# A change to a kernel

A Trainium2 kernel in raw Bass. Each change is traced through the code before it is run; then its result is given, and at the end why.

## The inputs

From the reference program:

~~~python
kernel_name = 'mk_gnn_resnorm_d4_gnn_r16_31a1ea'
~~~

The reference program's inputs, by name, type and shape:

~~~text
x: float32 [3125, 64]
src: int32 [103125]
dst: int32 [103125]
edge_attr_16: float32 [103125, 16]
edge_type_16: int32 [103125]
edge_type_4: int32 [103125]
edge_weight1: float32 [103125, 1]
L0_gnn_We: float32 [16, 64]
L0_gnn_be: float32 [64]
L0_gnn_W1: float32 [64, 64]
L0_gnn_b1: float32 [64]
L0_gnn_W2: float32 [64, 64]
L0_gnn_b2: float32 [64]
L1_gnn_We1: float32 [64, 128]
L1_gnn_as_e1: float32 [8, 16]
L1_gnn_ad_e1: float32 [8, 16]
L1_gnn_b_e1: float32 [128]
L1_gnn_bn1_g: float32 [128]
L1_gnn_bn1_b: float32 [128]
L1_gnn_We2: float32 [128, 256]
L1_gnn_as_e2: float32 [8, 32]
L1_gnn_ad_e2: float32 [8, 32]
L1_gnn_b_e2: float32 [32]
L1_gnn_Wd1: float32 [32, 128]
L1_gnn_as_d1: float32 [8, 16]
L1_gnn_ad_d1: float32 [8, 16]
L1_gnn_b_d1: float32 [128]
L1_gnn_bn2_g: float32 [128]
L1_gnn_bn2_b: float32 [128]
L1_gnn_Wd2: float32 [128, 512]
L1_gnn_as_d2: float32 [8, 64]
L1_gnn_ad_d2: float32 [8, 64]
L1_gnn_b_d2: float32 [64]
L2_gnn_W: float32 [4, 64, 64]
L2_gnn_b: float32 [4, 64]
L2_gnn_w_ih: float32 [192, 64]
L2_gnn_w_hh: float32 [192, 64]
L2_gnn_b_ih: float32 [192]
L2_gnn_b_hh: float32 [192]
L3_gnn_weight: float32 [16, 64, 64]
~~~

## The kernel

This version passes the check below. Parts that the changes do not touch are left out, as marked.

~~~python
from contextlib import ExitStack
import concourse.bass as bass
from concourse import mybir
ALU = mybir.AluOpType
ACT = mybir.ActivationFunctionType
AX = mybir.AxisListType.X
F32 = mybir.dt.float32
I32 = mybir.dt.int32
BF16 = mybir.dt.bfloat16
N, E, D = 3125, 103125, 64
NB = 25
NP = NB * 128
ACW = NP + 128
NS = 31
HALF = 50
NT = 806
NTP = 812
SP, SL = 116, 896
K = 13
# ... lines 20 to 24 left out
SW = 128 * NS
KG = 16
GR = [(c, min(KG, NT - c)) for c in range(0, NT, KG)]
NGR = len(GR)
SPL = 4064
class Sig:
    def __init__(self, sem, step=1):
        self.sem, self.step, self.sent, self.taken = sem, step, 0, 0
    def one(self):
        self.sent += self.step
        return self.sem, self.step
    def now(self):
        return self.sem, self.sent
    def next(self):
        self.taken += self.step
        return self.sem, self.taken
def build(nc, I, out):
    with ExitStack() as ctx:
        ctx.enter_context(nc.allow_non_contiguous_dma(reason="bias columns"))
        v, a, t, g, s = nc.vector, nc.scalar, nc.tensor, nc.gpsimd, nc.sync
        def sb(name, shape, dt=F32):
            return ctx.enter_context(nc.sbuf_tensor(name, shape, dt))
        def sig(name):
            return Sig(ctx.enter_context(nc.semaphore(name)))
        def dsig(name):
            return Sig(ctx.enter_context(nc.semaphore(name)), 16)
        def dram(name, shape, dt=F32):
            return nc.dram_tensor(name, shape, dt).ap()
        ps = [ctx.enter_context(nc.psum_tensor(f"ps{i}", [128, 512], F32)) for i in range(8)]
        V, A, T = sig("dve_done"), sig("act_done"), sig("pe_done")
        t2v, t2a, a2v = sig("pe_for_dve"), sig("pe_for_act"), sig("act_for_dve")
        const = sig("pool_consts")
        ident = sb("ident", [128, 128])
# ... lines 58 to 63 left out
        dst0 = sb("dst0", [128, 7], I32)
# ... lines 65 to 67 left out
        xT = pool[:, 0:NP]
        wl = pool[:, NP:NP + 1600]
        arena = pool[:, NP + 1600:NP + 1600 + 18716]
        ACC = sb("ACC", [128, 5 * SPL])
        acc4 = ACC[:, 0:4 * ACW].rearrange("p (i n) -> p i n", i=4)
# ... lines 73 to 96 stand in the diff
        brow = arena[0:1, 2000:2000 + NT]
        cb = arena[0:SP, 3000:3016]
        ws = arena[0:SP, 8000:8000 + SL]
# ... lines 100 to 124 left out
        mark = {}
# ... lines 126 to 136 left out
        def vector_scan(dst, src, back, init):
# ... lines 138 to 141 left out
            else:
                v.tensor_tensor_scan(out=dst, data0=ns[:, :], data1=src, initial=init,
# ... lines 144 to 150 stand in the diff
            v.wait_ge(*t2v.next())
            v.tensor_copy(er, ps[5][0:1, 0:SP]).then_inc(*V.one())
            v.memset(cr[:, SP - 1:SP] if back else cr[:, 0:1], 0.0).then_inc(*V.one())
# ... lines 154 to 293 left out
        def sync_multiplicity(gi):
# ... lines 295 to 302 left out
            if gi % 2 == 0:
                s.dma_start(cnt4[gi // 2][:, 0:2 * HALF * 128].rearrange("p (r c) -> p r c", r=8),
                            zero.unsqueeze(1).to_broadcast([128, 8, 1600])).then_inc(*filled.one())
        def tensor_prep():
            t.wait_ge(*const.now())
            t.wait_ge(*mark["brow"])
            for i, (lo, hi) in enumerate(HALVES):
                mm = t.matmul(ps[i][:, 0:hi - lo], ones[0:1, 0:128], brow[:, lo:hi], start=True, stop=True)
            mm.then_inc(*t2v.one())
            t.wait_ge(*mark["cb"])
# ... lines 313 to 319 stand in the diff
                t.wait_ge(*mark["carried", back])
                t.transpose(ps[6][0:SP, 0:1], cr, ident[0:1, 0:1]).then_inc(*t2v.one())
            t.wait_ge(*mark["ws"])
            for c0, m in ((0, 4), (4, 3)):
                for c in range(c0, c0 + m):
                    mm = t.transpose(ps[c0 // 4][:, SP * (c - c0):SP * (c - c0) + SP],
# ... lines 326 to 362 left out
        def vector_add_windows(gi, FA, o, added):
            regs = vector_windows(gi)
            for c, (k0, m) in enumerate(CHUNKS):
                bk = (NC_ * gi + c) % 6
                v.wait_ge(o["mm"].sem, NC_ * gi + c + 1)
                for i in range(m):
# ... lines 369 to 372 left out
                    add = v.tensor_tensor(out=win, in0=win, in1=ps[bk][0:FA, 128 * i:128 * i + 128], op=ALU.add)
# ... lines 374 to 378 left out
                    g.wait_ge(o["mm"].sem, NC_ * (gi - 1))
# ... lines 380 to 387 left out
                v.wait_ge(o["mm"].sem, NC_ * (gi - 1))
# ... lines 389 to 514 left out
                    a.wait_ge(o_l0["mm"].sem, NC_ * (gi - 1))
                a.wait_ge(*mark["l0_pre", gi])
                a.activation(mb[b][:, :, 0:64], gb0[b], ACT.Relu).then_inc(*o_l0["msg"].one())
        def tensor_l0():
            t.wait_ge(*w0.now())
            for gi in range(NG):
# ... lines 521 to 524 left out
                for k in range(K):
                    mm = t.matmul(ps[6 + k // 8][:, 64 * (k % 8):64 * (k % 8) + 64], ea[b][:, 128 * k:128 * k + 128],
                                  We, start=True, stop=True)
                mm.then_inc(*eam.one())
                t.wait_ge(o_l0["oh"].sem, gi + 1)
# ... lines 530 to 547 left out
        def gpsimd_l0():
            g.wait_ge(*lists.now())
            g.wait_ge(*mark["l0_ready"])
            gpsimd_gather(I["x"], srcT, gb0, arrived_l0, o_l0)
        vector_l0()
        scalar_l0()
# ... lines 554 to 559 stand in the diff
            v.wait_ge(*V.now())
# ... lines 561 to 565 left out
            v.wait_ge(*t2v.next())
# ... lines 567 to 593 left out
        def tensor_l0_end():
            t.wait_ge(*mark["cum"])
            for b in range(NB):
                mm = t.matmul(ps[7][:, b:b + 1], cum[:, 128 * b:128 * b + 128], onz[:, 0:1], start=True, stop=True)
# ... lines 598 to 604 left out
            for j, b0 in enumerate(range(0, NB, 8)):
                nb = min(8, NB - b0)
                if j >= 2:
                    t.wait_ge(*mark["mlp", j - 2])
                for b in range(b0, b0 + nb):
                    o = ps[2 + j % 2][:, D * (b - b0):D * (b - b0) + D]
                    t.matmul(o, xT[0:D, 128 * b:128 * b + 128], W2, start=True, stop=False)
                    mm = t.matmul(o, ones[0:1, 0:128], b2, start=False, stop=True)
                mm.then_inc(*t2v.one())
        vector_l0_end()
# ... lines 615 to 630 stand in the diff
        A5 = ACC[:, :].rearrange("p (i n) -> p i n", i=5)
        CHS = [(c, min(512, SW - c)) for c in range(0, SW, 512)]
        nsum = pool[:, 16300:16300 + ACW]
        def scatter_counts(c0, c1):
            for c in range(c0, c1):
                g.indirect_dma_start(
                    out=cnt_d, out_offset=bass.IndirectOffsetOnAxis(ap=cidx[:, c:c + 1], axis=0),
                    in_=cval[:, c:c + 1], in_offset=None).then_inc(*counted.one())
# ... lines 639 to 678 left out
        def vector_slot_nodes():
# ... lines 680 to 682 left out
            v.tensor_tensor(out=relS[:, 0:NS], in0=relS[:, 0:NS], in1=ps[6][:, 0:NS], op=ALU.subtract).then_inc(*V.one())
            v.wait_ge(*V.now())
        def tensor_slot_nodes():
            t.wait_ge(*tile_out.now())
            for b in range(NS):
                t.matmul(ps[7][:, b:b + 1], nrow[:, 128 * b:128 * b + 128], onec[0:1, 0:1], start=True, stop=True)
# ... lines 689 to 706 stand in the diff
            ini_d = dram(name + "_ini", (896, 8))
            sdt_d = edge_d.rearrange("(e q) h -> e (q h)", e=128)
            layer = "abcd".index(name)
            tm0, to0, tq0 = tile_mm.sent, tile_oh.sent, tile_out.sent
# ... lines 711 to 739 stand in the diff
                    v.tensor_tensor(out=pr, in0=w, in1=vec[0:kin, :], op=ALU.mult).then_inc(*V.one())
                    v.wait_ge(*V.now())
                    v.tensor_reduce(out=wa[:, 8 * k:8 * k + 8], in_=pr.rearrange("p (h c) -> p h c", h=8),
# ... lines 743 to 794 stand in the diff
                g.wait_ge(*mark["scores"])
# ... lines 796 to 822 stand in the diff
            half_no, before = {}, 0
            for gi in range(NGR):
                for c, n in halves(gi):
                    half_no[c] = before
                    before += 1
# ... lines 828 to 834 stand in the diff
            def vector_edge_scores(gi):
                b, (c, n) = gi % 2, GR[gi]
                k = c % RT
                v.wait_ge(gat_g[gi % 3].sem, g0[gi % 3] + 16 * sum(GR[x][1] for x in range(gi % 3, gi + 1, 3)))
                v.tensor_copy(sc[:, b, 0:8 * n].rearrange("p (k h) -> p k h", h=8),
                              gbr[:, k:k + n, 0:8]).then_inc(*packed.one())
            def vector_edge_logits(gi):
                b, (c, n) = gi % 2, GR[gi]
                r = 8 * n
                e, sg = et[0:r, b, :], seg[0:r, b, :]
                v.wait_ge(lists_g[b].sem, l0[b] + 32 * (gi // 2 + 1))
                v.wait_ge(eT.sem, et0 + gi + 1)
                v.tensor_tensor_scan(out=e, data0=sg[:, 0:128], data1=ps[7][0:r, 128:256], initial=iniT[0:r, gi:gi + 1],
                                     op0=ALU.add, op1=ALU.max).then_inc(*V.one())
                v.wait_ge(*V.now())
                v.tensor_tensor(out=e, in0=e, in1=ps[7][0:r, 0:128], op=ALU.add).then_inc(*V.one())
                v.wait_ge(*V.now())
                v.scalar_tensor_tensor(out=e, in0=e, scalar=0.2, in1=e, op0=ALU.mult, op1=ALU.max).then_inc(*V.one())
                v.wait_ge(*V.now())
                v.tensor_tensor_scan(out=fw[0:r, :], data0=sg[:, 0:128], data1=e, initial=-BIG, op0=ALU.add,
                                     op1=ALU.max).then_inc(*V.one())
                v.wait_ge(*V.now())
                v.tensor_tensor_scan(out=rv(ml[0:r, :]), data0=rv(sg[:, 1:129]), data1=rv(fw[0:r, :]), initial=-BIG,
                                     op0=ALU.add, op1=ALU.max).then_inc(*V.one())
                v.wait_ge(*V.now())
# ... lines 860 to 888 stand in the diff
                b, (c, n) = gi % 2, GR[gi]
# ... lines 890 to 910 stand in the diff
                for gi in range(NGR):
                    c, n = GR[gi]
                    _, regs = nc.values_load_multi_w_load_instructions(
                        dstT[0:1, c:c + n], engines=[mybir.EngineType.Activation], min_val=0, max_val=N,
# ... lines 915 to 926 stand in the diff
                t.transpose(ps[7][0:8 * n, 0:128], sc[:, b, 0:8 * n], ident[:, :]).then_inc(*eT.one())
            def tensor_turn_back(gi):
# ... lines 929 to 983 stand in the diff
                for gi in range(NGR):
                    b, (c, n) = gi % 2, GR[gi]
                    if gi >= 2:
                        s.wait_ge(logit.sem, lg0 + gi - 1)
                    s.dma_start(seg[:, b, :], seg_d[gi, :, :]).then_inc(*lists_g[b].one())
                    s.dma_start(sdl[:, b, 0:8 * n], sdt_d[:, 8 * c:8 * (c + n)]).then_inc(*lists_g[b].one())
# ... lines 990 to 1000 left out
            gpsimd_pass()
# ... lines 1002 to 1009 stand in the diff
                s.wait_ge(*wready.now())
                s.wait_ge(*slot_out.now())
                for j, o in ((1, negS), (0, conS), (2, lastS)):
# ... lines 1013 to 1020 stand in the diff
                v.tensor_tensor_scan(out=top, data0=negS[:, 0:SW], data1=m_, initial=-BIG, op0=ALU.add,
# ... lines 1022 to 1026 left out
                v.tensor_tensor(out=m_, in0=m_, in1=tops, op=ALU.subtract).then_inc(*V.one())
# ... lines 1028 to 1045 left out
            def scalar_shares():
                a.wait_ge(*mark["slot_x"])
                a.activation(Z[1][0:8, 0:SW], m_, ACT.Exp).then_inc(*a2v.one())
            def blocks(j):
                return range(4 * j, min(4 * j + 4, NS)) if 0 <= j < len(CHS) else ()
            def vector_merge():
                if layer == 0:
                    vector_slot_nodes()
                v.wait_ge(*V.now())
# ... lines 1055 to 1064 stand in the diff
                            v.wait_ge(slot_mm.sem, smm0 + b - 1)
                        v.tensor_tensor(out=shot[b % 2], in0=iota[:, :], in1=relS[:, b:b + 1].to_broadcast([128, 128]),
# ... lines 1067 to 1071 left out
            def vector_slot_add(b):
# ... lines 1073 to 1080 left out
                win = nsum[0:nout, bass.ds(held["regs"][b % 16], 128)]
# ... lines 1082 to 1095 left out
            def tensor_merge_slots():
                if layer == 0:
                    tensor_slot_nodes()
                t.wait_ge(*mark["shares"])
# ... lines 1100 to 1118 stand in the diff
                tensor_node(NS - 1)
            def vector_mean():
                if dst is not None:
                    v.wait_ge(gat_b.sem, b0_ + 16)
                    v.wait_ge(*slot_add.now())
# ... lines 1124 to 1146 stand in the diff
                v.wait_ge(*V.now())
                v.tensor_reduce(out=part, in_=x.rearrange("p (b n) -> p b n", b=25), axis=AX,
                                op=ALU.add).then_inc(*V.one())
                v.wait_ge(*V.now())
                v.tensor_reduce(out=p[:, 3:4], in_=part, axis=AX, op=ALU.add).then_inc(*V.one())
                v.wait_ge(*V.now())
                v.tensor_scalar(p[:, 3:4], p[:, 3:4], 1.0 / N, None, ALU.mult).then_inc(*V.one())
                v.wait_ge(*V.now())
                v.tensor_scalar(x, x, p[:, 3:4], None, ALU.subtract).then_inc(*V.one())
                v.wait_ge(*V.now())
                v.tensor_tensor(out=o, in0=x, in1=x, op=ALU.mult).then_inc(*V.one())
                v.wait_ge(*V.now())
                v.tensor_reduce(out=part, in_=o.rearrange("p (b n) -> p b n", b=25), axis=AX,
                                op=ALU.add).then_inc(*V.one())
                v.wait_ge(*V.now())
                v.tensor_reduce(out=p[:, 4:5], in_=part, axis=AX, op=ALU.add).then_inc(*V.one())
                v.wait_ge(*V.now())
                v.tensor_scalar(p[:, 4:5], p[:, 4:5], 1.0 / N, 1e-5, ALU.mult, ALU.add).then_inc(*V.one())
                mark["bn_var"] = V.now()
                v.wait_ge(*a2v.next())
                v.reciprocal(p[:, 5:6], p[:, 5:6]).then_inc(*V.one())
                v.wait_ge(*V.now())
                v.tensor_tensor(out=p[:, 5:6], in0=p[:, 5:6], in1=p[:, 1:2], op=ALU.mult).then_inc(*V.one())
                v.memset(xT[:, N:NP], 0.0).then_inc(*V.one())
                mark["bn_scale"] = V.now()
            def scalar_bn():
                a.wait_ge(*mark["bn_var"])
                a.activation(p[:, 5:6], p[:, 4:5], ACT.Sqrt).then_inc(*a2v.one())
                a.wait_ge(*mark["bn_scale"])
                a.activation(o, x, ACT.Relu, bias=p[:, 2:3], scale=p[:, 5:6]).then_inc(*A.one())
# ... lines 1177 to 1189 stand in the diff
        barrier()
        idx_in, w2 = dsig("idx_in"), dsig("w2_in")
        for dst_, src_ in ((ew, "ewT"), (idx16, "et16T")):
            s.dma_start(dst_, I[src_][:, :]).then_inc(*idx_in.one())
# ... lines 1194 to 1205 left out
        NR = len(ring)
# ... lines 1207 to 1340 left out
                t.wait_ge(o["oh"].sem, gi + 1)
# ... lines 1342 to 1519 left out
def kernel(**inputs):
# ... lines 1521 to 1532 left out
    rows = np.stack([dpad[t * 128:t * 128 + 130] for t in range(NGR * KG)])
    arr["dstR"] = np.repeat(rows.reshape(NGR, KG, 1, 130), 8, axis=2).reshape(NGR, 8 * KG, 130)
    nxt = rows[:NT, 2:].copy()
# ... lines 1536 to 1548 stand in the diff
    arr["et4T"] = lay_t(a["edge_type_4"])
# ... lines 1550 to 1574 left out
~~~

## The check

Each version is built for the chip and then run in the instruction-level simulator with its race detector on. The run must end, and the outputs must be finite and agree with the reference within bounds. A version can fail by a data race, a semaphore race, a deadlock, NaN or inf, wrong values, a read of memory that it has not written, or a refusal by the build. The simulator fills memory that was never written with NaN and refuses most reads of bytes that still belong to an earlier tile. The race detector takes semaphore waits and drains, with what follows from them, as order. Queue order serves between TensorE's matmuls and transposes, except in the row-tile case below; on another engine it does not order a compute instruction's write after an earlier compute instruction's read, whatever the distance. It also counts as data races, when nothing orders them, two engines on one PSUM bank and 32-partition quadrant, reads included; two matmuls from different row tiles of one tiling mode into one bank and quadrant; and two Pool instructions in which different Q7 cores both read or both write the same 16 partitions, the cores being counted from each operand's start partition. A wait on an engine's compute instruction covers its earlier compute instructions. Most reads of SBUF or PSUM bytes last written under another tensor's name are refused, padding included.

## Change 1, to the kernel above

~~~diff
--- before.py
+++ after.py
@@ -73,24 +73,23 @@
         acc = acc4[:, 0, :]
         wsT = sb("wsT", [128, NTP])
         sdn = sb("sdn", [128, NB, 8])
-        ssn = sb("ssn", [128, NB, 8])
         gates = acc4[0:D, 1, 0:1536]
         idx16 = acc4[:, 1, 1536:1536 + NT].bitcast(I32)
         ew = acc4[:, 1, 1536 + NT:1536 + 2 * NT]
-        cst = sb("cst_s", [128, 992])
-        hx = {16: cst[0:8, 0:128], 32: cst[0:8, 128:384], 64: cst[0:8, 384:896]}
-        sel = {32: cst[:, 896:928], 64: cst[:, 928:992]}
+        cst = sb("cst_s", [128, 1676])
+        hx = {16: cst[0:8, 0:144], 32: cst[0:8, 144:444], 64: cst[0:8, 444:1004]}
+        sel = {16: cst[:, 1004:1260], 32: cst[:, 1260:1356], 64: cst[:, 1356:1676]}
         endT = sb("endT", [128, NT])
-        small = sb("small", [128, 256])
+        small = sb("small", [128, 240])
         onec = sb("onec", [128, 1])
         cfl = sb("cfl", [SP, 2])
-        frow = sb("frow", [8, 2, SP])
+        aux = sb("aux", [128, 2 * SP])
+        frow = aux[0:8, :].rearrange("p (a q) -> p a q", a=2)
         node = sb("node", [128, NB], I32)
-        relS = sb("relS", [128, NS + 1])
-        winS = sb("winS", [1, NS + 1], I32)
-        first2 = sb("first2", [128, NB], I32)
-        fpair = sb("fpair", [128, NB, 2])
-        low = sb("low", [128, NB], I32)
+        relS = small[:, 208:240]
+        winS = aux[0:1, 100:132].bitcast(I32)
+        first2, low = aux[:, 0:NB].bitcast(I32), aux[:, NB:2 * NB].bitcast(I32)
+        fpair = aux[:, 50:100].rearrange("p (b k) -> p b k", k=2)
         ne = arena[0:SP, 9000:9000 + SL]
         dstS = arena[0:SP, 0:SL + 2].bitcast(I32)
         srcS = arena[0:SP, 4000:4000 + SL].bitcast(I32)
@@ -144,7 +143,7 @@
                                      op0=ALU.mult, op1=ALU.add).then_inc(*V.one())
         def vector_carry(ends, back):
             er, cr = small[0:1, 0:SP], small[0:1, SP:2 * SP]
-            res, cmp_ = small[0:SP, 240:241], small[0:SP, 248:249]
+            res, cmp_ = small[0:SP, 232:233], small[0:SP, 236:237]
             v.wait_ge(*V.now())
             v.tensor_copy(cmp_, ends).then_inc(*V.one())
             mark["ends", back] = V.now()
@@ -313,7 +312,7 @@
             for k in range(2):
                 mm = t.transpose(ps[2][0:8, SP * k:SP * (k + 1)], cb[:, 8 * k:8 * k + 8], ident[0:SP, 0:SP])
             mm.then_inc(*t2v.one())
-            cmp_, cr = small[0:SP, 248:249], small[0:1, SP:2 * SP]
+            cmp_, cr = small[0:SP, 236:237], small[0:1, SP:2 * SP]
             for back in (False, True):
                 t.wait_ge(*mark["ends", back])
                 t.transpose(ps[5][0:1, 0:SP], cmp_, ident[0:SP, 0:SP]).then_inc(*t2v.one())
@@ -554,6 +553,13 @@
         sync_l0()
         tensor_l0()
         gpsimd_l0()
+        L = "L1_gnn_"
+        gat_w = dsig("gat_w")
+        def sync_weights(kin, C, W_in, as_in, ad_in):
+            HC = 8 * C
+            s.dma_start(wl[0:kin, 0:HC], W_in[:, :]).then_inc(*gat_w.one())
+            for o, x in ((512, as_in), (1024, ad_in)):
+                s.dma_start(wl[:, o:o + HC], x.rearrange("h c -> (h c)").partition_broadcast(128)).then_inc(*gat_w.one())
         def vector_l0_end():
             v.wait_ge(*added_l0.now())
             v.memset(onz, 1.0).then_inc(*V.one())
@@ -615,16 +621,18 @@
         scalar_l0_end()
         tensor_l0_end()
         norm_and_transpose()
+        s.wait_ge(*mark["mlp", 3])
+        sync_weights(64, 16, I[L + "We1"], I[L + "as_e1"], I[L + "ad_e1"])
         barrier()
         packed, eT, mxT = sig("gat_packed"), sig("gat_eT"), sig("gat_maxT")
         logit, prob, wready = sig("gat_logit"), sig("gat_prob"), sig("gat_weighted")
         tile_mm, tile_oh, tile_out = sig("gat_tile_mm"), sig("gat_tile_oh"), sig("gat_tile_out")
         lists_g = [dsig("gat_lists0"), dsig("gat_lists1")]
-        gat_w, gat_d, gat_sc, gat_b = (dsig(f"gat_{x}") for x in ("w", "dd", "sc", "bias"))
+        gat_d, gat_sc, gat_b = (dsig(f"gat_{x}") for x in ("dd", "sc", "bias"))
         ini_in, ini_out, ini_back = dsig("gat_ini_in"), dsig("gat_ini_out"), dsig("gat_ini_back")
-        tab = [dsig(f"gat_table{j}") for j in range(4)]
+        tab = dsig("gat_table")
         gat_g = [dsig(f"gat_rows{j}") for j in range(3)]
-        slots_in = dsig("gat_slots_in")
+        slots_in, bn_in = dsig("gat_slots_in"), dsig("bn_in")
         flag_in, slot_out = dsig("flag_in"), dsig("slot_out")
         scale_mm, scaled, turned, turn_out = sig("gat_scale_mm"), sig("gat_scaled"), sig("gat_turned"), sig("gat_turn_out")
         slot_hot, slot_mm, slot_add = sig("gat_slot_hot"), sig("gat_slot_mm"), sig("gat_slot_add")
@@ -689,18 +697,26 @@
             mm = t.matmul(ps[6][:, 0:NS], ones[0:1, 0:128], nrow[:, 0:SW].rearrange("o (b c) -> o b c", c=128)[:, :, 0],
                           start=True, stop=True)
             mm.then_inc(*t2v.one())
-        def gat(name, kin, C, W_in, as_in, ad_in, dst):
+        PLANES = {16: (72, 2, 64), 32: (100, 3, 64), 64: (112, 5, 96)}
+        BK = (0, 1, 2, 3, 5, 6, 7)
+        STORES = ((0, 8), (8, 8), (16, 8), (24, 1))
+        def gat(name, kin, C, dst, following, bn):
             HC = 8 * C
             RW = HC + 8
-            na = HC // 128
+            M, NPL, MX = PLANES[C]
+            RS = M * NPL
+            mxc = M * (NPL - 1) + MX
             nout = 128 if dst is None else C
+            S, R = {16: (4, 3), 32: (2, 3), 64: (2, 2)}[C]
             w = wl[0:kin, 0:HC]
             av, dv = wl[:, 512:512 + HC], wl[:, 1024:1024 + HC]
             ht = dram(name + "_h", (NP, RW))
             dtb = dram(name + "_d", (NP, 8))
-            hb = [arena[:, j * RW:(j + 1) * RW] for j in range(4)]
-            pr = arena[0:kin, 4 * RW:4 * RW + HC]
-            wa = arena[0:kin, 4 * RW + HC:4 * RW + HC + 16]
+            hb = arena[:, 0:NB * RW].rearrange("p (b f) -> p b f", f=RW)
+            pr = arena[0:kin, NB * RW:NB * RW + HC]
+            wa = arena[0:kin, NB * RW + HC:NB * RW + HC + 16]
+            CB = 512 // HC
+            chunks = [(b0, min(CB, NB - b0)) for b0 in range(0, NB, CB)]
             sco = ps[4][:, 0:16 * NB].rearrange("p (b k) -> p b k", k=16)
             ini = small[:, 96:152].rearrange("p (j h) -> p j h", h=8)
             iniT = small[:, 152:208]
@@ -711,29 +727,29 @@
             pk0, et0, mx0, lg0, pb0, wr0 = (x.sent for x in (packed, eT, mxT, logit, prob, wready))
             sc_0, sd_0, tn0, to_0, hot0, smm0, sad0 = (
                 x.sent for x in (scale_mm, scaled, turned, turn_out, slot_hot, slot_mm, slot_add))
-            tab0 = [x.sent for x in tab]
             g0 = [x.sent for x in gat_g]
             l0 = [x.sent for x in lists_g]
-            w0_, d0_, sc0, b0_ = (x.sent for x in (gat_w, gat_d, gat_sc, gat_b))
+            d0_, sc0, b0_ = (x.sent for x in (gat_d, gat_sc, gat_b))
+            weights = gat_w.now()
             ii0, io0, ib0 = ini_in.sent, ini_out.sent, ini_back.sent
             def sync_table():
-                s.dma_start(w, W_in[:, :]).then_inc(*gat_w.one())
-                s.dma_start(av, as_in.rearrange("h c -> (h c)").partition_broadcast(128)).then_inc(*gat_w.one())
-                s.dma_start(dv, ad_in.rearrange("h c -> (h c)").partition_broadcast(128)).then_inc(*gat_w.one())
                 if layer == 0:
                     sync_slot_map()
                 s.wait_ge(*mark["scores"])
                 s.dma_start(dtb.rearrange("(b p) h -> p b h", p=128), sdn[:, :, :]).then_inc(*gat_d.one())
-                for b in range(NB):
-                    s.wait_ge(*mark["row_s", b])
-                    s.wait_ge(*mark["row_h", b])
-                    s.dma_start(ht[128 * b:128 * b + 128, :], hb[b % 4]).then_inc(*tab[b % 4].one())
+                s.wait_ge(*mark["row_s"])
+                for b0, n in STORES:
+                    for i, (c0, m) in enumerate(chunks):
+                        if c0 < b0 + n and c0 + m > b0:
+                            s.wait_ge(*mark["row_h", i])
+                    s.dma_start(ht[128 * b0:128 * (b0 + n), :].rearrange("(b p) f -> p b f", p=128),
+                                hb[:, b0:b0 + n, :]).then_inc(*tab.one())
                 s.wait_ge(ini_in.sem, ii0 + 16 * 7)
                 s.dma_start(ini_d.rearrange("(j p) h -> p j h", p=128), ini).then_inc(*ini_out.one())
                 s.wait_ge(*ini_out.now())
                 s.dma_start(fw[0:56, :], ini_d.rearrange("(g k) h -> g (k h)", k=KG)).then_inc(*ini_back.one())
             def vector_table():
-                v.wait_ge(gat_w.sem, w0_ + 48)
+                v.wait_ge(*weights)
                 v.wait_ge(*V.now())
                 for k, vec in ((0, av), (1, dv)):
                     v.wait_ge(*V.now())
@@ -743,52 +759,51 @@
                                     axis=AX, op=ALU.add).then_inc(*V.one())
                 mark["wa"] = V.now()
                 v.wait_ge(*t2v.next())
-                v.tensor_copy(ssn[:, :, :], sco[:, :, 0:8]).then_inc(*V.one())
                 v.tensor_copy(sdn[:, :, :], sco[:, :, 8:16]).then_inc(*V.one())
                 mark["scores"] = V.now()
-                v.wait_ge(*V.now())
-                for b in range(NB):
-                    j = b % 4
-                    if b >= 4:
-                        v.wait_ge(tab[j].sem, tab0[j] + 16 * (b // 4))
-                    v.tensor_copy(hb[j][:, 0:8], ssn[:, b, :]).then_inc(*V.one())
-                    mark["row_s", b] = V.now()
-                    if b % 2:
+                v.tensor_copy(hb[:, :, 0:8], sco[:, :, 0:8]).then_inc(*V.one())
+                mark["row_s"] = V.now()
+                for i, (b0, n) in enumerate(chunks):
+                    if i % 2:
                         v.wait_ge(*t2v.next())
-                        v.tensor_copy(hb[j][:, 8:RW], ps[j][:, 0:HC]).then_inc(*V.one())
-                        mark["row_h", b] = V.now()
-                v.memset(ACC[:, 0:(na + 1) * SPL], 0.0).then_inc(*V.one())
+                        v.tensor_copy(hb[:, b0:b0 + n, 8:RW],
+                                      ps[BK[i % 7]][:, 0:n * HC].rearrange("p (b f) -> p b f", f=HC)).then_inc(*V.one())
+                        mark["row_h", i] = V.now()
+                v.memset(ACC[:, 0:NPL * SPL], 0.0).then_inc(*V.one())
                 mark["sums_zero"] = V.now()
-                for j in range(4):
-                    v.wait_ge(tab[j].sem, tab0[j] + 16 * len(range(j, NB, 4)))
-                v.memset(pm[:, :, :, :], 0.0).then_inc(*V.one())
+                v.wait_ge(*tab.now())
+                if RS > RW + 8:
+                    v.memset(gbr[:, :, RW:RS], 0.0).then_inc(*V.one())
                 v.wait_ge(*t2v.next())
-                v.tensor_copy(iniT, ps[6][:, 0:56]).then_inc(*V.one())
+                v.tensor_copy(iniT, ps[4][:, 448:504]).then_inc(*V.one())
                 v.wait_ge(*V.now())
             def scalar_table():
-                for b in range(0, NB, 2):
-                    j = b % 4
-                    if b >= 4:
-                        a.wait_ge(tab[j].sem, tab0[j] + 16 * (b // 4))
-                    a.wait_ge(*t2a.next())
-                    a.activation(hb[j][:, 8:RW], ps[j][:, 0:HC], ACT.Copy).then_inc(*A.one())
-                    mark["row_h", b] = A.now()
+                for i, (b0, n) in enumerate(chunks):
+                    if i % 2 == 0:
+                        a.wait_ge(*t2a.next())
+                        a.activation(hb[:, b0:b0 + n, 8:RW],
+                                     ps[BK[i % 7]][:, 0:n * HC].rearrange("p (b f) -> p b f", f=HC),
+                                     ACT.Copy).then_inc(*A.one())
+                        mark["row_h", i] = A.now()
             def tensor_table():
-                t.wait_ge(gat_w.sem, w0_ + 48)
+                t.wait_ge(*weights)
                 t.wait_ge(*mark["wa"])
                 for b in range(NB):
                     mm = t.matmul(ps[4][:, 16 * b:16 * b + 16], xT[0:kin, 128 * b:128 * b + 128], wa,
                                   start=True, stop=True)
                 mm.then_inc(*t2v.one())
-                for b in range(NB):
-                    if b >= 4:
-                        t.wait_ge(*mark["row_h", b - 4])
-                    t.matmul(ps[b % 4][:, 0:HC], xT[0:kin, 128 * b:128 * b + 128], w, start=True,
-                             stop=True).then_inc(*(t2v if b % 2 else t2a).one())
-                for b in range(NB - 4, NB):
-                    t.wait_ge(*mark["row_h", b])
+                for i, (b0, n) in enumerate(chunks):
+                    if i >= 7:
+                        t.wait_ge(*mark["row_h", i - 7])
+                    for b in range(b0, b0 + n):
+                        mm = t.matmul(ps[BK[i % 7]][:, HC * (b - b0):HC * (b - b0 + 1)], xT[0:kin, 128 * b:128 * b + 128],
+                                      w, start=True, stop=True)
+                    mm.then_inc(*(t2v if i % 2 else t2a).one())
+                for i in range(max(len(chunks) - 7, 0), len(chunks)):
+                    t.wait_ge(*mark["row_h", i])
+                t.wait_ge(*mark["row_s"])
                 t.wait_ge(ini_back.sem, ib0 + 16)
-                t.transpose(ps[6][:, 0:56], fw[0:56, :], ident[0:56, 0:56]).then_inc(*t2v.one())
+                t.transpose(ps[4][:, 448:504], fw[0:56, :], ident[0:56, 0:56]).then_inc(*t2v.one())
             def gpsimd_table():
                 if layer == 0:
                     gpsimd_flags()
@@ -796,27 +811,29 @@
                 g.wait_ge(*mark["start"])
                 g.wait_ge(*zeroed.now())
                 for b in range(NB):
+                    if b == 8:
+                        g.wait_ge(gat_d.sem, d0_ + 16)
+                        for j in range(7):
+                            g.indirect_dma_start(out=ini[:, j, :], out_offset=None, in_=dtb,
+                                                 in_offset=bass.IndirectOffsetOnAxis(ap=dst0[:, j:j + 1], axis=0)
+                                                 ).then_inc(*ini_in.one())
                     rows = min(128, N + 1 - 128 * b)
                     g.indirect_dma_start(
                         out=edge_d, out_offset=bass.IndirectOffsetOnAxis(ap=start[0:rows, b:b + 1], axis=0),
                         in_=sdn[0:rows, b, :], in_offset=None).then_inc(*gat_sc.one())
-                g.wait_ge(gat_d.sem, d0_ + 16)
-                for j in range(7):
-                    g.indirect_dma_start(out=ini[:, j, :], out_offset=None, in_=dtb,
-                                         in_offset=bass.IndirectOffsetOnAxis(ap=dst0[:, j:j + 1], axis=0)
-                                         ).then_inc(*ini_in.one())
-            RT = 32 if na == 4 else 48
-            OHT = 24 if na == 4 else 32
-            o0 = RT * RW
+            RT = 32 if C == 64 else 48
+            OHT = 24 if C == 64 else 32
+            o0 = RT * RS
             o1 = o0 + OHT * 128
-            gbr = pool[:, 0:o0].rearrange("p (k f) -> p k f", f=RW)
+            gbr = pool[:, 0:o0].rearrange("p (k f) -> p k f", f=RS)
             ohr = pool[:, o0:o1].rearrange("p (k f) -> p k f", f=128)
-            pm = pool[:, o1:o1 + 1280].rearrange("p (b k f) -> p b k f", b=2, f=40)
-            et = pool[:, o1 + 1280:o1 + 1536].rearrange("p (b f) -> p b f", b=2)
-            sdl = pool[:, o1 + 1536:o1 + 1792].rearrange("p (b f) -> p b f", b=2)
-            seg = pool[:, o1 + 1792:o1 + 2050].rearrange("p (b f) -> p b f", b=2)
-            fw, ml = pool[:, o1 + 2050:o1 + 2178], pool[:, o1 + 2178:o1 + 2306]
-            sc = pool[:, o1 + 2306:o1 + 2562].rearrange("p (b f) -> p b f", b=2)
+            et = pool[:, o1:o1 + 256].rearrange("p (b f) -> p b f", b=2)
+            sdl = pool[:, o1 + 256:o1 + 512].rearrange("p (b f) -> p b f", b=2)
+            seg = pool[:, o1 + 512:o1 + 770].rearrange("p (b f) -> p b f", b=2)
+            fw, ml = pool[:, o1 + 770:o1 + 898], pool[:, o1 + 898:o1 + 1026]
+            sc = pool[:, o1 + 1026:o1 + 1282].rearrange("p (b f) -> p b f", b=2)
+            def set_of(tile):
+                return tile // S + 1
             def halves(gi):
                 c, n = GR[gi]
                 return [(c + k, min(8, n - k)) for k in range(0, n, 8)]
@@ -828,7 +845,7 @@
             def vector_edge_onehot(c, n):
                 h, k = half_no[c], c % OHT
                 if h >= OHT // 8:
-                    v.wait_ge(tile_mm.sem, tm0 + c - OHT + 8)
+                    v.wait_ge(tile_mm.sem, tm0 + set_of(c - OHT + 7))
                 v.tensor_tensor(out=ohr[:, k:k + n, :], in0=iota[:, :].unsqueeze(1).to_broadcast([128, n, 128]),
                                 in1=rel[:, c:c + n].unsqueeze(2).to_broadcast([128, n, 128]),
                                 op=ALU.is_equal).then_inc(*tile_oh.one())
@@ -860,29 +877,32 @@
                 v.tensor_tensor(out=e, in0=e, in1=ml[0:r, :], op=ALU.subtract).then_inc(*logit.one())
             def vector_edge_weights(gi):
                 b, (c, n) = gi % 2, GR[gi]
-                if gi >= 2:
-                    v.wait_ge(tile_mm.sem, tm0 + GR[gi - 1][0])
+                rows = gbr[:, c % RT:c % RT + n, :]
                 v.wait_ge(mxT.sem, mx0 + gi + 1)
-                v.tensor_tensor(out=pm[:, b, 0:n, 0:8], in0=ps[7][:, 256:256 + 8 * n].rearrange("p (k h) -> p k h", h=8),
+                v.tensor_tensor(out=rows[:, :, 0:8], in0=ps[6][:, 0:8 * n].rearrange("p (k h) -> p k h", h=8),
                                 in1=wsT[:, c:c + n].unsqueeze(2).to_broadcast([128, n, 8]), op=ALU.mult).then_inc(*V.one())
-                v.tensor_tensor(out=pm[:, b, 0:n, 32:40],
-                                in0=ps[7][:, 384:384 + 8 * n].rearrange("p (k h) -> p k h", h=8),
+                v.tensor_tensor(out=rows[:, :, mxc:mxc + 8],
+                                in0=ps[6][:, 128:128 + 8 * n].rearrange("p (k h) -> p k h", h=8),
                                 in1=endT[:, c:c + n].unsqueeze(2).to_broadcast([128, n, 8]), op=ALU.mult).then_inc(*V.one())
                 v.wait_ge(*V.now())
                 for c1, m in halves(gi):
-                    k, j = c1 % RT, c1 - c
-                    gv = gbr[:, k:k + m, 8:RW].rearrange("p k (h c) -> p k h c", h=8)
-                    v.tensor_tensor(out=gv, in0=gv, in1=pm[:, b, j:j + m, 0:8].unsqueeze(3).to_broadcast([128, m, 8, C]),
+                    j = c1 - c
+                    gv = rows[:, j:j + m, 8:RW].rearrange("p k (h c) -> p k h c", h=8)
+                    v.tensor_tensor(out=gv, in0=gv, in1=rows[:, j:j + m, 0:8].unsqueeze(3).to_broadcast([128, m, 8, C]),
                                     op=ALU.mult).then_inc(*wready.one())
+            def vector_edge_prepare(gi):
+                hs = halves(gi)
+                vector_edge_scores(gi)
+                vector_edge_onehot(*hs[0])
+                vector_edge_logits(gi)
+                if len(hs) > 1:
+                    vector_edge_onehot(*hs[1])
             def vector_pass():
+                vector_edge_prepare(0)
                 for gi in range(NGR):
-                    hs = halves(gi)
-                    vector_edge_scores(gi)
-                    vector_edge_onehot(*hs[0])
-                    vector_edge_logits(gi)
-                    if len(hs) > 1:
-                        vector_edge_onehot(*hs[1])
                     vector_edge_weights(gi)
+                    if gi + 1 < NGR:
+                        vector_edge_prepare(gi + 1)
                     if layer == 0:
                         vector_slot_map(gi)
             def scalar_exp(gi):
@@ -890,21 +910,30 @@
                 e = et[0:8 * n, b, :]
                 a.wait_ge(logit.sem, lg0 + gi + 1)
                 a.activation(e, e, ACT.Exp).then_inc(*prob.one())
+            def planes(tile):
+                st, k = tile // S, tile % S
+                if C == 16:
+                    return [ps[2 * (st % R) + k // 2][0:M, 256 * (k % 2):256 * (k % 2) + 256]]
+                if C == 32:
+                    return [ps[2 * (st % R) + k][0:M, 0:384]]
+                return [ps[2 * (st % R) + k][0:M, 0:512], ps[4 + st % R][0:M, 128 * k:128 * k + 128]]
             def scalar_slots(tile, reg):
-                a.wait_ge(tile_mm.sem, tm0 + tile + 1)
-                if tile:
-                    a.wait_ge(tile_out.sem, tq0 + tile)
-                win = A5[:, :, tile:SPL]
-                if na < 4:
-                    a.activation(win[:, 0:na + 1, bass.ds(reg, 128)],
-                                 ps[tile % 7][:, 0:128 * (na + 1)].rearrange("p (i c) -> p i c", c=128),
-                                 ACT.Copy).then_inc(*tile_out.one())
+                last = tile % S == S - 1 or tile == NT - 1
+                if tile % S == 0:
+                    a.wait_ge(tile_mm.sem, tm0 + set_of(tile))
+                    if tile:
+                        a.wait_ge(tile_out.sem, tq0 + set_of(tile) - 1)
                 else:
-                    a.activation(win[:, 0:4, bass.ds(reg, 128)],
-                                 ps[tile % 4][:, 0:512].rearrange("p (i c) -> p i c", c=128), ACT.Copy).then_inc(*A.one())
-                    a.activation(win[0:40, 4, bass.ds(reg, 128)], ps[4 + tile % 3][0:40, 0:128],
-                                 ACT.Copy).then_inc(*tile_out.one())
                     a.wait_ge(*A.now())
+                win = A5[0:M, :, tile:SPL]
+                pl = planes(tile)
+                if C == 64:
+                    a.activation(win[:, 0:4, bass.ds(reg, 128)], pl[0].rearrange("p (i c) -> p i c", c=128),
+                                 ACT.Copy).then_inc(*A.one())
+                    a.activation(win[:, 4, bass.ds(reg, 128)], pl[1], ACT.Copy).then_inc(*(tile_out if last else A).one())
+                else:
+                    a.activation(win[:, 0:NPL, bass.ds(reg, 128)], pl[0].rearrange("p (i c) -> p i c", c=128),
+                                 ACT.Copy).then_inc(*(tile_out if last else A).one())
             def scalar_pass():
                 a.wait_ge(*mark["sums_zero"])
                 scalar_exp(0)
@@ -915,12 +944,10 @@
                         skip_runtime_bounds_check_because="dstT is clamped to 0..N when it is loaded")
                     for k in range(n):
                         scalar_slots(c + k, regs[k])
-                        if k == 10:
+                        if k == 7 and gi + 1 < NGR:
                             scalar_exp(gi + 1)
             def tensor_turn_scores(gi):
                 b, (c, n) = gi % 2, GR[gi]
-                if gi:
-                    t.wait_ge(wready.sem, wr0 + half_no[GR[gi - 1][0]] + 1)
                 t.wait_ge(lists_g[b].sem, l0[b] + 32 * (gi // 2 + 1))
                 t.transpose(ps[7][0:8 * n, 128:256], sdl[:, b, 0:8 * n], ident[:, :])
                 t.wait_ge(packed.sem, pk0 + gi + 1)
@@ -929,55 +956,52 @@
                 b, (c, n) = gi % 2, GR[gi]
                 r = 8 * n
                 t.wait_ge(logit.sem, lg0 + gi + 1)
-                t.transpose(ps[7][:, 384:384 + r], ml[0:r, :], ident[0:r, 0:r])
+                t.transpose(ps[6][:, 128:128 + r], ml[0:r, :], ident[0:r, 0:r])
                 t.wait_ge(prob.sem, pb0 + gi + 1)
-                t.transpose(ps[7][:, 256:256 + r], et[0:r, b, :], ident[0:r, 0:r]).then_inc(*mxT.one())
-            def tensor_tile(gi, k):
-                b, tile = gi % 2, GR[gi][0] + k
-                if k % 8 == 0:
+                t.transpose(ps[6][:, 0:r], et[0:r, b, :], ident[0:r, 0:r]).then_inc(*mxT.one())
+            def tensor_tile(tile):
+                if tile % 8 == 0:
                     t.wait_ge(wready.sem, wr0 + half_no[tile] + 1)
                     t.wait_ge(tile_oh.sem, to0 + half_no[tile] + 1)
-                ring_ = 7 if na < 4 else 3
-                if tile >= ring_:
-                    t.wait_ge(tile_out.sem, tq0 + tile - ring_ + 1)
-                fb = ps[tile % 7] if na < 4 else ps[tile % 4]
-                db = ps[tile % 7][0:40, 128 * na:128 * na + 128] if na < 4 else ps[4 + tile % 3][0:40, 0:128]
-                oh = ohr[:, tile % OHT, :]
-                for i in range(na):
-                    t.matmul(fb[:, 128 * i:128 * i + 128], gbr[:, tile % RT, 8 + 128 * i:136 + 128 * i], oh,
-                             start=True, stop=True)
-                t.matmul(db, pm[:, b, k, :], oh, start=True, stop=True).then_inc(*tile_mm.one())
+                if tile % S == 0 and tile >= R * S:
+                    t.wait_ge(tile_out.sem, tq0 + set_of(tile) - R)
+                pl, oh = planes(tile), ohr[:, tile % OHT, :]
+                for i in range(NPL):
+                    o = pl[i // 4][:, 128 * (i % 4):128 * (i % 4) + 128]
+                    mm = t.matmul(o, gbr[:, tile % RT, M * i:M * i + M], oh, start=True, stop=True)
+                if tile % S == S - 1 or tile == NT - 1:
+                    mm.then_inc(*tile_mm.one())
             def tensor_pass():
                 tensor_turn_scores(0)
                 tensor_turn_back(0)
                 for gi in range(NGR):
-                    for k in range(GR[gi][1]):
-                        tensor_tile(gi, k)
-                        if k == 7:
-                            tensor_turn_scores(gi + 1)
-                        if k == 12:
+                    c, n = GR[gi]
+                    if gi + 1 < NGR:
+                        tensor_turn_scores(gi + 1)
+                    for k in range(n):
+                        tensor_tile(c + k)
+                        if k == 11 and gi + 1 < NGR:
                             tensor_turn_back(gi + 1)
             def gpsimd_pass():
-                for j in range(4):
-                    g.wait_ge(*tab[j].now())
+                g.wait_ge(*tab.now())
                 for gi in range(NGR):
                     c0, n = GR[gi]
                     for c in range(c0, c0 + n):
-                        if c >= RT:
-                            g.wait_ge(tile_mm.sem, tm0 + c - RT + 1)
+                        if c >= RT and c % S == 0:
+                            g.wait_ge(tile_mm.sem, tm0 + set_of(c - RT))
                         g.indirect_dma_start(
-                            out=gbr[:, c % RT, :], out_offset=None, in_=ht,
+                            out=gbr[:, c % RT, 0:RW], out_offset=None, in_=ht,
                             in_offset=bass.IndirectOffsetOnAxis(ap=srcT[:, c:c + 1], axis=0)).then_inc(*gat_g[gi % 3].one())
-                    if layer == 3:
-                        scatter_counts(390 + 6 * gi, 396 + 6 * gi)
+                        if layer == 3:
+                            scatter_counts(180 + 566 * c // NT, 180 + 566 * (c + 1) // NT)
+                g.wait_ge(*tile_out.now())
                 if layer < 3:
-                    scatter_counts(130 * layer, 130 * layer + 130)
+                    scatter_counts(60 * layer, 60 * layer + 60)
                 else:
-                    scatter_counts(390 + 6 * NGR, NT)
+                    scatter_counts(746, NT)
             def sync_pass():
                 s.wait_ge(gat_sc.sem, sc0 + 16 * NB)
-                for x in tab:
-                    s.wait_ge(*x.now())
+                s.wait_ge(*tab.now())
                 if layer == 0:
                     for x in fseg_out:
                         s.wait_ge(*x.now())
@@ -1002,8 +1026,8 @@
             Z = [pool[:, 4064 * j:4064 * (j + 1)] for j in range(4)]
             ybuf = [pool[:, 19700 + 128 * j:19828 + 128 * j] for j in range(2)]
             shot = [pool[:, 19956 + 128 * j:20084 + 128 * j] for j in range(2)]
-            negS, conS, lastS = Z[0][32:40, 0:SW + 1], Z[0][0:8, 0:SW + 1], Z[3][0:8, 0:SW]
-            m_, den = A5[32:40, na, 0:SW], A5[0:8, na, 0:SW]
+            negS, conS, lastS = Z[0][MX:MX + 8, 0:SW + 1], Z[0][0:8, 0:SW + 1], Z[3][0:8, 0:SW]
+            m_, den = A5[MX:MX + 8, NPL - 1, 0:SW], A5[0:8, 0, 0:SW]
             si0 = slots_in.sent
             def sync_slots():
                 s.wait_ge(*tile_mm.now())
@@ -1013,8 +1037,14 @@
                     s.dma_start(o, slot_d[j, 0:o.shape[1]].partition_broadcast(8)).then_inc(*slots_in.one())
                 if dst is not None:
                     s.dma_start(small[0:C, 0:1], dst[1].unsqueeze(1)).then_inc(*gat_b.one())
+                else:
+                    for j, x in enumerate(bn):
+                        s.dma_start(small[:, j:j + 1], x.unsqueeze(1)).then_inc(*bn_in.one())
+                s.wait_ge(*mark["shares"])
+                if following is not None:
+                    sync_weights(*following)
             def vector_slots():
-                top, tops, wgt, tot = Z[1][32:40, 0:SW], Z[2][32:40, 0:SW], Z[1][0:8, 0:SW], Z[2][0:8, 0:SW]
+                top, tops, wgt, tot = Z[1][MX:MX + 8, 0:SW], Z[2][MX:MX + 8, 0:SW], Z[1][0:8, 0:SW], Z[2][0:8, 0:SW]
                 v.wait_ge(*tile_out.now())
                 v.wait_ge(slots_in.sem, si0 + 48)
                 v.memset(nsum[:, :], 0.0).then_inc(*V.one())
@@ -1055,10 +1085,10 @@
                 for j in range(len(CHS) + 1):
                     if j < len(CHS):
                         c, w_ = CHS[j]
-                        for i in range(na):
-                            v.wait_ge(scale_mm.sem, sc_0 + j * na + i + 1)
-                            x = A5[:, i, c:c + w_]
-                            v.tensor_tensor(out=x, in0=x, in1=ps[(j * na + i) % 3][:, 0:w_],
+                        for i in range(NPL):
+                            v.wait_ge(scale_mm.sem, sc_0 + j * NPL + i + 1)
+                            x = A5[0:M, NPL - 1 - i, c:c + w_]
+                            v.tensor_tensor(out=x, in0=x, in1=ps[(j * NPL + i) % 3][0:M, 0:w_],
                                             op=ALU.mult).then_inc(*scaled.one())
                     for b in blocks(j - 1):
                         if b >= 2:
@@ -1100,19 +1130,19 @@
                 for j in range(len(CHS) + 1):
                     if j < len(CHS):
                         c, w_ = CHS[j]
-                        for i in range(na):
-                            n = j * na + i
+                        for i in range(NPL):
+                            n, p = j * NPL + i, NPL - 1 - i
                             if n >= 3:
                                 t.wait_ge(scaled.sem, sd_0 + n - 2)
-                            t.matmul(ps[n % 3][:, 0:w_], hx[C][:, 128 * i:128 * i + 128], den[:, c:c + w_], start=True,
+                            t.matmul(ps[n % 3][0:M, 0:w_], hx[C][:, M * p:M * p + M], den[:, c:c + w_], start=True,
                                      stop=True).then_inc(*scale_mm.one())
                     for b in blocks(j - 1):
-                        t.wait_ge(scaled.sem, sd_0 + na * j)
+                        t.wait_ge(scaled.sem, sd_0 + NPL * j)
                         if b >= 2:
                             t.wait_ge(turn_out.sem, to_0 + b - 1)
-                        for i in range(na):
-                            mm = t.matmul(ps[3 + b % 2][:, 0:nout], A5[:, i, 128 * b:128 * b + 128],
-                                          ident[:, :] if dst is None else sel[C], start=(i == 0), stop=(i == na - 1))
+                        for i in range(NPL):
+                            mm = t.matmul(ps[3 + b % 2][:, 0:nout], A5[0:M, i, 128 * b:128 * b + 128],
+                                          sel[C][0:M, nout * i:nout * i + nout], start=(i == 0), stop=(i == NPL - 1))
                         mm.then_inc(*turned.one())
                         if b:
                             tensor_node(b - 1)
@@ -1124,23 +1154,20 @@
                     v.tensor_scalar(dst[0][0:C, 0:NP], nsum[0:C, 0:NP], 0.125, small[0:C, 0:1], ALU.mult,
                                     ALU.add).then_inc(*V.one())
             vector_slots()
+            sync_slots()
             scalar_shares()
             vector_merge()
             scalar_merge()
             tensor_merge_slots()
-            sync_slots()
             vector_mean()
             for e in (v, a, t, g, s):
                 e.wait_ge(*slot_add.now())
             barrier()
-        bn_in = dsig("bn_in")
-        def batchnorm(b_in, g_in, bb_in):
+        def batchnorm():
             p = small[:, 0:8]
             part = small[:, 16:41]
             x = nsum[:, 0:N]
             o = xT[:, 0:N]
-            for j, src in enumerate((b_in, g_in, bb_in)):
-                s.dma_start(p[:, j:j + 1], src.unsqueeze(1)).then_inc(*bn_in.one())
             def vector_bn():
                 v.wait_ge(*bn_in.now())
                 v.tensor_scalar(x, x, p[:, 0:1], None, ALU.add).then_inc(*V.one())
@@ -1177,13 +1204,14 @@
             vector_bn()
             scalar_bn()
             barrier()
-        L = "L1_gnn_"
-        gat("a", 64, 16, I[L + "We1"], I[L + "as_e1"], I[L + "ad_e1"], None)
-        batchnorm(I[L + "b_e1"], I[L + "bn1_g"], I[L + "bn1_b"])
-        gat("b", 128, 32, I[L + "We2"], I[L + "as_e2"], I[L + "ad_e2"], (xT, I[L + "b_e2"]))
-        gat("c", 32, 16, I[L + "Wd1"], I[L + "as_d1"], I[L + "ad_d1"], None)
-        batchnorm(I[L + "b_d1"], I[L + "bn2_g"], I[L + "bn2_b"])
-        gat("d", 128, 64, I[L + "Wd2"], I[L + "as_d2"], I[L + "ad_d2"], (xT, I[L + "b_d2"]))
+        gat("a", 64, 16, None, (128, 32, I[L + "We2"], I[L + "as_e2"], I[L + "ad_e2"]),
+            (I[L + "b_e1"], I[L + "bn1_g"], I[L + "bn1_b"]))
+        batchnorm()
+        gat("b", 128, 32, (xT, I[L + "b_e2"]), (32, 16, I[L + "Wd1"], I[L + "as_d1"], I[L + "ad_d1"]), None)
+        gat("c", 32, 16, None, (128, 64, I[L + "Wd2"], I[L + "as_d2"], I[L + "ad_d2"]),
+            (I[L + "b_d1"], I[L + "bn2_g"], I[L + "bn2_b"]))
+        batchnorm()
+        gat("d", 128, 64, (xT, I[L + "b_d2"]), None, None)
         vector_add_transposed()
         tensor_add_transposed(xT)
         norm_and_transpose()
@@ -1536,13 +1564,11 @@
     nxt[:, 127] = -1
     arr["dstN"] = nxt.T
     arr["dst0"] = pad(dpad[1::128], 896, N)[:896].reshape(7, 128).T
-    cst = np.zeros((128, 992), np.float32)
-    for o, c in ((0, 16), (128, 32), (384, 64)):
+    cst = np.zeros((128, 1676), np.float32)
+    for o, q, c, m, n in ((0, 1004, 16, 72, 128), (144, 1260, 32, 100, 32), (444, 1356, 64, 112, 64)):
         f = np.arange(8 * c)
-        cst[f // c, o + f] = 1
-    f = np.arange(128)
-    cst[f, 896 + f % 32] = 1
-    cst[f, 928 + f % 64] = 1
+        cst[f // c, o + 8 + f] = 1
+        cst[(8 + f) % m, q + n * ((8 + f) // m) + f % n] = 1
     arr["cst"] = cst
     arr["dstT"] = lay_t(a["dst"], N)
     arr["et4S"] = pad(a["edge_type_4"], SP * SL).reshape(SP, SL)
~~~

### Trace

1. The diff in order.
 - Tensors: `ssn` and several small tensors go. `cst` grows to 1676 columns and `small` shrinks to 240. `relS`, `winS`, `first2`, `low`, `fpair` and `frow` become views of `small` and `aux`.
 - `vector_carry` and its transposes: columns 240/248 become 232/236.
 - Weights: `sync_weights` loads `wl` before the layer, on `gat_w`.
 - Semaphores: four `tab` semaphores become one, and `bn_in` moves.
 - `gat`: a `PLANES` layout (M, NPL, MX), all 25 rows in `hb`, chunked matmuls over seven banks, four stores, iniT in `ps[4]` columns 448:504.
 - Gathers: `ini` gathers move into the scatter loop. `gbr` rows widen to RS and `pm` goes.
 - Pass: the sets S, R; prob transposes in `ps[6]`; vector prepares one group ahead.
 - Slots: MX rows, reversed planes, `sync_slots` traced after `vector_slots`, next weights prefetched.
 - Batchnorm loads move to `sync_slots`. The host `cst` is rebuilt.

2. Small views. `er` is 0:116, `cr` 116:232, and `res` and `cmp_` are 232 and 236, so they are disjoint. `ini` 96:152, `iniT` 152:208 and `relS` 208:240 are disjoint. In `aux`, `first2` 0:25, `low` 25:50, `fpair` 50:100 and `winS` 100:132 are disjoint. Their hidden users cannot be traced further.

3. Row layout.
 - C=16: RW=136, RS=144, mxc=72+64=136, which ends at 144.
 - C=32: RW=264, RS=300, mxc=264, which ends at 272, leaving 272:300 as padding.
 - C=64: RW=520, RS=560, mxc=448+96=544, which ends at 552, leaving 520:544 and 552:560.
 The padding is zeroed by `v.memset(gbr[:, :, RW:RS], 0.0)` under `if RS > RW + 8`: false for C=16, true for 32 and 64. No padding byte stays unwritten.

4. Pool extent. C=64 gives 32*560+24*128+1282=22274, the same end as the old layout (32*520+3072+2562), so it fits. `hb` plus `pr` and `wa` take 13000+528 of the arena's 18716 columns.

5. Table chunks, C=16: CB=4 gives seven chunks, one per bank in BK. C=32: CB=2 gives 13 chunks, and chunk 7 waits for `row_h` 0. The t2v increments are the score matmuls, then the odd chunks, then the iniT transpose. The vector consumes them in that order. Is `ps[4]` rewritten under the `row_s` read? `t.wait_ge(*mark["row_s"])` precedes the transpose, and `sdn`'s copy is earlier on the vector. This closes.

6. Does the vector's new `v.wait_ge(*tab.now())` cover the stores? `now()` returns `self.sent` at the moment the Python line runs. The store increments happen through `tab.one()` in `sync_table`. That function reads `mark["scores"]`, `mark["row_s"]` and the odd `mark["row_h", i]`, which only `vector_table` sets. In layer a those keys do not exist until `vector_table` has run, so `vector_table` is traced first. Therefore `tab.sent` is 0 in layer a and 64 in layer b, where 64 is the total already reached by layer a's four stores. The wait is vacuous for the present layer. The old line named a future value: `tab0[j] + 16 * len(range(j, NB, 4))`.

7. Does layer a suffer? With C=16 the padding memset is skipped. The vector's next write into the pool is after `t2v.next()`, in `vector_edge_scores`, which waits on `gat_g`. The Pool gathers wait on `tab.now()` in `gpsimd_pass`, which needs the table's `one()` calls to be traced; the pass follows the table in program structure. `scalar_exp` follows logits. Layer a therefore seems ordered.

8. Layer b, C=32. `hb` is pool columns 4800:11400. `gbr` is pool columns 0:14400 in rows of 300. The memset touches 264:300, 564:600, ... for 48 rows; the row k=16 piece is 5064:5100, inside `hb`, and the k=0 piece is 264:300, inside `xT`. Ordering before it on the vector: `t2v.next()` up to odd chunk 11, then the ACC memset, then the empty wait. Chunk 12 (block 24) is an even chunk: its matmul reads `xT` columns 3072:3200 and `w`, and ScalarE writes its `hb` block at columns 11144:11400. The vector does not wait on t2a or A.

9. Could another edge order the memset after the stores? The stores are issued on sync behind `row_s`, `row_h` and `gat_d`'s issue, and signal only `tab`. The vector waits next on t2v for the iniT transpose, and that stands after the memset in the queue. The t2v waits before it order only matmuls. So the four DMAs reading `hb[:, b0:b0+n, :]` are unordered with the memset. The Trainium skill's DMA page says that only the full completion semaphore tells that a DMA is done. The memset at 11064:11100 (k=36) and 5064:5100 hits bytes that the stores read, and 11364:11400 (k=37) hits chunk 12's block, written by ScalarE.

10. Is this only a matter of timing? No order chain exists at all, and the large ACC memset only delays the vector. A detector going by waits reports it whatever the timing. Layer d repeats it with RS=560 over `hb` 4800:17800.

11. Remaining places. `ps[6]` reuse: `tensor_turn_back(gi+1)` at k=11 follows the `wready` wait of gi, so the vector has finished reading it. `ps[7]`: turn_scores(gi+1) follows turn_back(gi)'s wait on `logit`. Accumulator banks: C=16 uses 0 to 5, C=64 uses 0 to 5, clear of 6 and 7. Waits on `tile_out` by sets: with R=3, set 3 waits for one set out, which closes. The weights prefetch waits on `mark["shares"]`, whose deciding lines are left out.

12. Weighing. The certain fault is the stale `tab.now()` in `vector_table`, which leaves the padding memset of layer b unordered against the row stores, ScalarE's last chunk and the last matmul reading the pool. Damaged table rows could also follow, but the unordered accesses are met first. The forecast is a data race in the second layer.

Verdict before the run: it fails with a data race (chance of passing: 5 in 100).

### Result

The version failed with a data race.

~~~text
RaceCondition: Single-core race (core 0)
WRITE(pool) without proper synchronization with prior op READ(pool) which is PE instruction #3792, but this WRITE is only synchronized with PE instructions through #3791.
Prior Instruction I-31575 :  PE Matmult wait:S[dve_done]>=2095 out=[dt.float32@ps6_set:[[512, 128], [1, 256]]] in=[dt.float32@pool_set+3200:[[23516, 128], [1, 256]], dt.float32@pool_set+3072:[[23516, 128], [1, 128]]] start_tensor_calc=True stop_tensor_calc=True tile_size=(128, 128) tile_position=(0, 0)  update:S[pe_for_act]++1
Current Instruction I-31500 : DVE Memset wait:S[gat_table]>=64 out=[dt.float32@pool_set+264:[[23516, 128], [300, 48], [1, 36]]] mode=Const constant=0  update:S[dve_done]++1
~~~

## Trying a fix

Step 6 found it: the Memset I-31500 waits `gat_table`>=64, layer a's total. Its piece 3264:3300 hits `w` (3200:3456), read by chunk 12's Matmult I-31575, PE #3792. The wait must name this layer's four stores, which follow every `row_h`.

~~~diff
--- before.py
+++ after.py
@@ -728,4 +728,5 @@
             sc_0, sd_0, tn0, to_0, hot0, smm0, sad0 = (
                 x.sent for x in (scale_mm, scaled, turned, turn_out, slot_hot, slot_mm, slot_add))
+            tab0 = tab.sent
             g0 = [x.sent for x in gat_g]
             l0 = [x.sent for x in lists_g]
@@ -772,5 +773,5 @@
                 v.memset(ACC[:, 0:NPL * SPL], 0.0).then_inc(*V.one())
                 mark["sums_zero"] = V.now()
-                v.wait_ge(*tab.now())
+                v.wait_ge(tab.sem, tab0 + 16 * len(STORES))
                 if RS > RW + 8:
                     v.memset(gbr[:, :, RW:RS], 0.0).then_inc(*V.one())
~~~

The wait becomes 128 in layer b and 256 in layer d. The last store follows all `row_h` marks, so it also covers chunk 12's matmul and ScalarE's copy. No cycle arises: the stores precede sync's wait on `ini_in` and need nothing after the memset. The waits of Pool and sync on `tab.now()` are traced after the stores. The wider layouts of layers b and d have yet to run, and left-out users of the new views remain a risk. Chance of passing: 77 in 100.

The patched version passed the check.

The patched version passed, so the check confirms the new target and the wider layouts of the later layers; the patched version was not run on a chip. The patch cures the fault and gives up no part of the change, only the chance for the memset to overlap the stores, as the kernel before the change did for its memset of `pm`. That the Pool and sync waits follow the stores in tracing rests partly on left-out calls.

## Why change 1 failed

`now()` names the count traced so far, so a wait traced ahead of its increments can name a total that an earlier layer has already reached. The earlier kernel's `tab0[j] + 16 * len(range(j, NB, 4))` named the coming count. That only waits and drains order one engine after another comes from the check's statement. The Trainium skill's overview calls unsynchronised access to the same memory a real hazard.

The trace in hindsight. The forecast was right. Step 6 decided it by evaluating `tab.sent` at trace time, and step 8 found the even chunk 12, whose matmul reads `w` with no vector wait on t2a. Step 9's "ordered only matmuls" is too narrow: chunk 11's matmuls wait on `row_h` 4, so the t2v wait also covers ScalarE's copies of chunks 0, 2 and 4, though no store; the copies of chunks 6, 8 and 10 stay unordered, as that of chunk 12 does. The trace did not work out the memset's overlap with `w`.

Step 6 inferred the call order from the `mark` keys, because the calls are left out; the threshold in the message settles it. The store and ScalarE pairs of steps 8 and 9, and layer d in step 10, follow from the code but the run did not name them; the same repaired wait covers them. Steps 2 and 11 left doubts on unseen lines, which the patched version settles for the simulator.

To carry over. When a wait takes its target from `now()`, for instance where per-buffer waits with computed targets are merged, check that the increments it must cover are traced before that call, and evaluate the target in a later layer, where an old total can already satisfy it.
